# A change to a kernel

A Trainium2 kernel in raw Bass. Each change is traced through the code before it is run; then its result is given, and at the end why.

## The inputs

From the reference program:

~~~python
kernel_name = 'mk_flamingo_gated_d4_seqx_r8_c29ca9'
~~~

The reference program's inputs, by name, type and shape:

~~~text
x: float32 [16, 56, 256]
ctx_512: float32 [16, 1500, 64]
g_xattn: float32 [4]
g_ffn: float32 [4]
L0_xattn_Wq: float32 [256, 256]
L0_xattn_Wkv_expand: float32 [512, 64]
L0_xattn_Wout: float32 [256, 256]
L0_ffn_Wg: float32 [16, 256]
L0_ffn_W1: float32 [16, 176, 256]
L0_ffn_W2: float32 [16, 256, 176]
L0_ffn_W3: float32 [16, 176, 256]
L0_ffn_W1s: float32 [352, 256]
L0_ffn_W2s: float32 [256, 352]
L0_ffn_W3s: float32 [352, 256]
L1_xattn_Wq: float32 [2048, 256]
L1_xattn_w_kc_q: float32 [16, 128, 192]
L1_xattn_w_kc_kv: float32 [16, 128, 64]
L1_xattn_W_qr: float32 [16, 192, 64]
L1_xattn_W_kr: float32 [16, 64, 64]
L1_xattn_Wo: float32 [256, 2048]
L1_ffn_weight: float8_e4m3fn [256, 256]
L1_ffn_weight_scale: float32 []
L1_ffn_input_scale: bfloat16 []
L2_xattn_Wq: float32 [2048, 256]
L2_xattn_w_kc_q: float32 [16, 128, 192]
L2_xattn_w_kc_kv: float32 [16, 128, 64]
L2_xattn_W_qr: float32 [16, 192, 64]
L2_xattn_W_kr: float32 [16, 64, 64]
L2_xattn_Wo: float32 [256, 2048]
L2_ffn_router_w: float32 [256, 8]
L2_ffn_gate_w: float32 [8, 256, 512]
L2_ffn_up_w: float32 [8, 256, 512]
L2_ffn_down_w: float32 [8, 512, 256]
L3_xattn_Wq: float32 [2048, 256]
L3_xattn_w_kc_q: float32 [16, 128, 192]
L3_xattn_w_kc_kv: float32 [16, 128, 64]
L3_xattn_W_qr: float32 [16, 192, 64]
L3_xattn_W_kr: float32 [16, 64, 64]
L3_xattn_Wo: float32 [256, 2048]
L3_ffn_router_w: float32 [16, 256]
L3_ffn_expert_bias: float32 [16]
L3_ffn_gate_proj: float32 [16, 256, 224]
L3_ffn_up_proj: float32 [16, 256, 224]
L3_ffn_down_proj: float32 [16, 224, 256]
~~~

## The kernel

This version passes the check below. Parts that the changes do not touch are left out, as marked.

~~~python
from contextlib import ExitStack
import numpy as np
import concourse.bass as bass
from concourse import mybir
FP32 = mybir.dt.float32
F32R = mybir.dt.float32r
BF16 = mybir.dt.bfloat16
U8 = mybir.dt.uint8
I32 = mybir.dt.int32
ALU = mybir.AluOpType
ACT = mybir.ActivationFunctionType
AX = mybir.AxisListType
B, S, H, L, D = 16, 56, 256, 1500, 64
NH, K, CQ = 16, 128, 192
T = B * S
NT = T // 128
KC = H // 128
HALF = T // 2
NP = NH // 2
KP = 125
NC = L // KP
SB = 500
NS = L // SB
# ... lines 24 to 33 left out
class Count:
    def __init__(self, eng, sem):
        self.eng, self.sem, self.n = eng, sem, 0
# ... lines 37 to 39 left out
    def link(self, ins):
        self.mark(ins)
        self.eng.wait_ge(self.sem, self.n)
class Semaphores:
    EACH = 40
    def __init__(self, nc, stack):
        self.sets = [[stack.enter_context(nc.semaphore(f"set{i}_{n}")) for n in range(self.EACH)] for i in range(2)]
# ... lines 47 to 57 left out
class Stage:
    semaphores = None
    def __init__(self, nc, name):
        self.nc, self.name, self.stack, self.started = nc, name, ExitStack(), False
    def __enter__(self):
        self.stack.__enter__()
        return self
    def __exit__(self, *a):
        return self.stack.__exit__(*a)
    def sb(self, name, shape, dt=FP32):
        return self.stack.enter_context(self.nc.sbuf_tensor(f"{self.name}_{name}", shape, dt))
# ... lines 69 to 73 left out
def from_first(eng, steps, step):
    step(0, True)
    with eng.Fori(1, steps) as i:
        step(i, False)
def load_inputs(nc, G):
    with Stage(nc, "load") as st:
        loaded, k0_done, tanh_done = st.sem("loaded"), st.sem("k0_done"), st.sem("tanh_done")
        k0 = st.sb("k0", [128, T])
        with nc.Block() as block:
            @block.sync
            def _(sp):
                Stage.semaphores.clear_earlier(sp)
                for dst, src in ((G["x"][:, :, :], G["x_in"]), (G["ident"][:, :], G["ident_in"]),
                                 (G["v0"][:, :, :], G["ctx0N"]), (k0[0:64, :], G["ctx0T"]), (k0[64:128, :], G["ctx0T"]),
                                 (G["gate"][:, 0:4], G["g_xattn"].broadcast_to([128, 4])),
                                 (G["gate"][:, 4:8], G["g_ffn"].broadcast_to([128, 4]))):
# ... lines 90 to 98 left out
                dve.wait_ge(k0_done, 1)
                dve.tensor_tensor(G["k0"][:, 1, :], k0[:, :], G["k0"][:, 0, :].bitcast(FP32),
                                  ALU.subtract).then_inc(k0_done, 1)
class Rotation:
    def __init__(self, G, st):
        self.G = G
# ... lines 105 to 111 stand in the diff
        self.sin_n, self.cos_n, self.sum_n, self.turned, self.hi_t, self.lo_t = (
            st.sem(n) for n in ("sin_n", "cos_n", "sum_n", "turned", "hi_t", "lo_t"))
    def load_tables(self, sp):
        for dst, src in ((self.cosN, "cosN"), (self.sinN, "sinN")):
            sp.dma_start(dst[:, :], self.G[src]).then_inc(self.tables, 16)
    def load(self, sp, m, u, fresh):
        if not fresh:
            sp.wait_ge(self.sum_n, 2 * m - 2)
        sp.dma_start(self.cn[:, u], self.G["ctxN"][bass.ds(m * 2, 2)].rearrange("b p n -> p b n")
                     ).then_inc(self.in_n[u], 16)
    def store_values(self, sp, m):
# ... lines 123 to 133 stand in the diff
            pool.wait_ge(self.sum_n, 2 * m)
        pool.tensor_tensor(self.cm[:], self.cn[:, u], self.sinN[:, :].unsqueeze(1).broadcast_to([KP, 2, NC * D]),
                           ALU.mult).then_inc(self.sin_n, 1)
    def cosines(self, dve, m, u):
        dve.wait_ge(self.sin_n, m + 1)
        dve.tensor_tensor(self.cn[:, u], self.cn[:, u], self.cosN[:, :].unsqueeze(1).broadcast_to([KP, 2, NC * D]),
# ... lines 140 to 148 left out
            dve.tensor_tensor(cr[:, :, :, e], cn[:, :, :, e], cm[:, :, :, 1 - e], ALU.add).then_inc(self.sum_n, 1)
    def turn(self, pe, m, g, first):
        pe.wait_ge(self.sum_n, 2 * m + 2)
        if not first:
            pe.wait_ge(self.lo_t, 3 * m + g)
        for c in range(CG):
# ... lines 155 to 169 stand in the diff
        HD = H // NH
        if l == 0:
            shapes = {"wq": [HD, NH, H], "wk": [HD, NH, D], "wv": [HD, NH, D], "wo": [HD, NH, H]}
        else:
            shapes = {"wqr": [D, NH, CQ], "wkr": [D, NH, D], "wc": [K, NH, CQ] if l == 2 else [CQH, 2, NH, K],
                      "wq": [K, NH, H], "wv": [K, NH, D], "wo": [K, NH, H]}
        self.tiles = {n: st.sb(n, shape) for n, shape in shapes.items()}
        self.sources = {n: G[f"L{l}_{n}"] for n in shapes}
# ... lines 178 to 184 left out
def normalise(nc, G, name, W=None):
    x, xT, PS, ident = G["x"], G["xT"], G["PS"], G["ident"]
    with Stage(nc, name) as st:
# ... lines 188 to 193 left out
        with nc.Block() as block:
            @block.sync
            def _(sp):
                Stage.semaphores.clear_earlier(sp)
                if W:
                    W.load(sp, weights_in)
                    W.wait(sp, weights_in)
# ... lines 201 to 220 left out
            def _(act):
                act.wait_ge(var_ready, 1)
                act.activation(sd[:, :], ve[:, :], ACT.Sqrt).then_inc(sqrt_done, 1)
                for i in range(NT):
                    act.wait_ge(tr_done, i + 1)
                    act.activation(xT[:, :, 128 * i:128 * i + 128],
                                   PS[i][:, 0:256].rearrange("p (k n) -> p k n", k=KC), ACT.Copy).then_inc(copied, 1)
# ... lines 228 to 235 left out
def fold_small(nc, G, W, A, Bm):
    PS = G["PS"]
    wq, wk, wv, wo = (W[n] for n in ("wq", "wk", "wv", "wo"))
    with Stage(nc, "fold0") as st:
        a_ready, b_ready, a_done, b_done = (st.sem(n) for n in ("a_ready", "b_ready", "a_done", "b_done"))
        with nc.Block() as block:
# ... lines 242 to 260 left out
            def _(act):
                for g in range(4):
                    act.wait_ge(a_ready, g + 1)
                    act.activation(A[:, :, 4 * g:4 * g + 4, :],
                                   PS[g][:, :].rearrange("p (k h d) -> p k h d", k=KC, h=4),
                                   ACT.Copy).then_inc(a_done, 1)
# ... lines 267 to 272 left out
def fold_latent(nc, G, l, W, A, Bm, Q=None, N=None):
    PS = G["PS"]
    rotated = Q is not None
    wq, wqr, wkr, wv, wo, wc = (W[n] for n in ("wq", "wqr", "wkr", "wv", "wo", "wc"))
    with Stage(nc, f"fold{l}") as st:
# ... lines 278 to 282 left out
        with nc.Block() as block:
# ... lines 284 to 329 left out
            def _(act):
                for g in range(4):
                    act.wait_ge(n_ready, g + 1)
                    act.activation(Nn[:, :, 4 * g:4 * g + 4, :],
                                   PS[g][0:CQH, :].rearrange("p (c h d) -> p c h d", c=2, h=4),
                                   ACT.Copy).then_inc(n_done, 1)
                if rotated:
                    for h in range(NH):
                        act.wait_ge(a_ready, h + 1)
                        act.activation(Q[:, 0, h, :, :], PS[h % 4][:, 0:KC * CQ].rearrange("p (k q) -> p k q", k=KC),
                                       ACT.Copy).then_inc(a_high, 1)
                    return
                for g in range(2):
                    act.wait_ge(m_ready, g + 1)
                    act.activation(M[:, 8 * g:8 * g + 8, :], PS[g][:, :].rearrange("p (h d) -> p h d", h=8),
                                   ACT.Copy).then_inc(m_done, 1)
                for g in range(4):
                    act.wait_ge(a_ready, g + 1)
                    act.activation(A[:, :, 4 * g:4 * g + 4, :],
                                   PS[4 + g][:, :].rearrange("p (k h d) -> p k h d", k=KC, h=4),
                                   ACT.Copy).then_inc(a_done, 1)
# ... lines 351 to 362 left out
QUERY_GROUPS = [(2 * m + o, e) for m in range(NP // 2) for e in range(2) for o in range(2)]
def queries(nc, G, l, A, q_all, stored):
    PS, xT = G["PS"], G["xT"]
    with Stage(nc, f"q{l}") as st:
        q_ready, hi_done, lo_done = (st.sem(n) for n in ("q_ready", "hi_done", "lo_done"))
        groups = QUERY_GROUPS
        with nc.Block() as block:
            @block.tensor
            def _(pe):
                for n, (p, e) in enumerate(groups):
# ... lines 373 to 379 left out
            split_queries(block, PS, q_all, groups, q_ready, hi_done, lo_done)
            if stored:
                store_queries(block, G, q_all, groups, lo_done, st.sem("stored"))
# ... lines 383 to 386 left out
def store_queries(block, G, q_all, groups, lo_done, stored):
    @block.sync
    def _(sp):
        Stage.semaphores.clear_earlier(sp)
        store_groups(sp, G, q_all, groups, lo_done, stored)
def store_groups(sp, G, q_all, groups, lo_done, stored):
    for n in range(1, len(groups), 2):
        p, e = groups[n]
        sp.wait_ge(lo_done, 2 * n + 2)
        b0, c0 = B // 2 * e, 2 * (p - 1) * S
        sp.dma_start(G["q"][b0:b0 + B // 2, :, c0:c0 + 4 * S].rearrange("b p n -> p b n"),
                     q_all[:, b0:b0 + B // 2, 2 * (p - 1):2 * (p + 1), :].rearrange("p b h s -> p b (h s)").bitcast(FP32)
                     ).then_inc(stored, 16)
    sp.wait_ge(stored, 16 * (len(groups) // 2))
def split_queries(block, PS, q_all, groups, q_ready, hi_done, lo_done):
# ... lines 402 to 406 left out
    def _(act):
        for n, (p, e) in enumerate(groups):
            act.wait_ge(q_ready, n + 1)
            for odd in range(2):
                src, hi, _ = places(n, p, e, odd)
                act.activation(hi, src, ACT.Copy).then_inc(hi_done, 1)
    @block.vector
    def _(dve):
        for n, (p, e) in enumerate(groups):
            dve.wait_ge(hi_done, 2 * n + 2)
            for odd in range(2):
                src, hi, lo = places(n, p, e, odd)
                dve.tensor_tensor(lo, src, hi.bitcast(FP32), ALU.subtract).then_inc(lo_done, 1)
def rotated_queries(nc, G, Q, N, q_all):
    PS, xT = G["PS"], G["xT"]
    with Stage(nc, "q2") as st:
        cos, sin = st.sb("cos", [CQH, 2, S]), st.sb("sin", [CQH, 2, S])
        tc, ts = st.sb("tc", [CQH, 4, 2, HALF]), st.sb("ts", [CQH, 4, 2, HALF])
        xs = st.sb("xs", [128, 2, KC, T], F32R)
# ... lines 426 to 428 left out
        stored = st.sem("stored")
        units = [(p, e, odd) for p, e in QUERY_GROUPS for odd in range(2)]
        with nc.Block() as block:
            @block.sync
            def _(sp):
# ... lines 434 to 436 left out
                store_groups(sp, G, q_all, [(p, e) for p, e, odd in units if not odd], lo_done, stored)
# ... lines 438 to 474 left out
            def _(act):
                act.activation(xs[:, 0], xT[:, :, :], ACT.Copy).then_inc(x_high, 1)
                for g in range(len(units) // 2):
                    act.wait_ge(q_ready, 2 * g + 2)
                    for odd in range(2):
                        src, hi, _ = places(g, odd)
                        act.activation(hi, src, ACT.Copy).then_inc(hi_done, 1)
            @block.vector
            def _(dve):
                def lows(g):
                    dve.wait_ge(hi_done, 2 * g + 2)
                    for odd in range(2):
                        src, hi, lo = places(g, odd)
                        dve.tensor_tensor(lo, src, hi.bitcast(FP32), ALU.subtract).then_inc(lo_done, 1)
# ... lines 489 to 491 left out
                for u in range(len(units)):
# ... lines 493 to 495 left out
                    for c in range(2):
                        src = PS[4 + u % 2 * 2 + c][0:CQH, 0:HALF].rearrange("p (b s) -> p b s", s=S)
                        for dst, tab in ((tc[:, u % 4, c, :], cos[:, c, :]), (ts[:, u % 4, 1 - c, :], sin[:, 1 - c, :])):
                            dve.tensor_tensor(dst.rearrange("p (b s) -> p b s", s=S), src,
                                              tab.unsqueeze(1).broadcast_to([CQH, B // 2, S]),
# ... lines 501 to 510 left out
def attend_short(nc, G, q_all, ctxT):
    PS, ident, k0, v0 = G["PS"], G["ident"], G["k0"], G["v0"]
    SCALE = float(H // NH) ** -0.5
    W0 = 4 * 128
    LAST = B // 2 - 1
    with Stage(nc, "att0") as st:
        mask = st.sb("mask", [128, NT, S])
        pw = st.sb("p", [128, 2, (NT - 1) * S + 128])
        pT = st.sb("pT", [S, 2, T])
# ... lines 520 to 524 left out
        mask_in, s_ready, masked, maxed, centred, exp_done, summed, inverted = (
            st.sem(n) for n in ("mask_in", "s_ready", "masked", "maxed", "centred", "exp_done", "summed", "inverted"))
        t_ready, t_copied, o_ready, o_scaled, c_ready, c_copied, placed = (
            st.sem(n) for n in ("t_ready", "t_copied", "o_ready", "o_scaled", "c_ready", "c_copied", "placed"))
        rot = Rotation(G, st)
        def pairs(eng, step):
# ... lines 531 to 537 stand in the diff
                Stage.semaphores.clear_earlier(sp)
                sp.dma_start(mask[:, :, :], G["mask0"]).then_inc(mask_in, 16)
                rot.load_tables(sp)
                def step(i, m, u, first, fresh):
                    rot.load(sp, m, u, fresh)
# ... lines 543 to 553 stand in the diff
                    for s in range(2):
                        if not first:
                            pe.wait_ge(masked, 2 * m + s - 1)
                        q = q_all[:, 2 * m + s].rearrange("p h s -> p (h s)")
                        for t in range(NT):
                            for part in range(2):
# ... lines 560 to 563 left out
                def step(m):
# ... lines 565 to 574 left out
                    if not first:
                        rot.turn(pe, m - 1, 0, m == 1)
# ... lines 577 to 585 left out
                    if not first:
                        rot.turn(pe, m - 1, 1, False)
                    if m < LAST:
                        scores(m + 1, False)
                    if not first:
                        rot.turn(pe, m - 1, 2, False)
# ... lines 592 to 603 left out
                for g in range(3):
                    rot.turn(pe, LAST, g, False)
            @block.vector
            def _(dve):
                dve.wait_ge(mask_in, 16)
                dve.wait_ge(rot.tables, 32)
                def step(i, m, u, first, fresh):
                    for s in range(2):
# ... lines 612 to 618 left out
                        dve.tensor_tensor(p[s], p[s], mx[:, s, :].unsqueeze(2).broadcast_to([128, NT, S]),
                                          ALU.subtract).then_inc(centred, 1)
                    rot.cosines(dve, m, u)
                    for s in range(2):
                        n = 2 * m + s + 1
                        dve.wait_ge(exp_done, n)
                        dve.tensor_reduce(rs[:, s, :], p[s], AX.X, ALU.add).then_inc(summed, 1)
# ... lines 626 to 632 stand in the diff
                        dve.wait_ge(o_ready, n)
                        dve.tensor_tensor(oc[:, s, 0:NT, :], PS[4 + s][:, 0:NT * D].rearrange("p (t d) -> p t d", t=NT),
# ... lines 635 to 647 stand in the diff
                    for s in range(2):
                        act.wait_ge(centred, 2 * m + s + 1)
                        act.activation(p[s], p[s], ACT.Exp, scale=SCALE).then_inc(exp_done, 1)
                    for s in range(2):
                        for g, (a, z) in enumerate(((0, W0), (W0, T))):
                            act.wait_ge(t_ready, 2 * (2 * m + s) + g + 1)
# ... lines 654 to 660 stand in the diff
                        act.wait_ge(c_ready, 2 * m + s + 1)
                        for odd in range(2):
# ... lines 663 to 669 stand in the diff
                pool.memset(pw[:, :, NT * S:], 0.0).then_inc(pad_done, 1)
                pool.wait_ge(rot.tables, 32)
                def place(m):
                    for s in range(2):
                        pool.wait_ge(c_copied, 2 * (2 * m + s) + 2)
                        for odd in range(2):
                            place_context(pool, ctxT, cT[:, s], (2 * m + s) * S, odd, placed)
                            pool.wait_ge(placed, 2 * (2 * m + s) + odd + 1)
                def step(i, m, u, first, fresh):
                    rot.sines(pool, i, m, u, first)
                    if not first:
                        pool.wait_ge(rot.sin_n, m + 1)
                        place(m - 1)
                pairs(pool, step)
                place(LAST)
def copy_context(act, bank, cT, odd, c_copied):
    n = (NT + 1 - odd) // 2
    tiles = cT.rearrange("p h s -> p (h s)").rearrange("p (t r) -> p t r", r=128)
    act.activation(tiles[:, odd:NT:2, :], bank[64 * odd:64 * odd + D, 0:128 * n].rearrange("p (t r) -> p t r", r=128),
                   ACT.Copy).then_inc(c_copied, 1)
def place_context(pool, ctxT, cT, at, odd, placed):
    pool.tensor_copy(ctxT[64 * odd:64 * odd + 64, :, bass.ds(at, S)],
                     cT.rearrange("p (h two) s -> p two h s", two=2)[:, odd]).then_inc(placed, 1)
def attend_long(nc, G, l, ctxT):
    PS = G["PS"]
    with Stage(nc, f"att{l}") as st:
        kh, kl = st.sb("kh", [128, 4, L], F32R), st.sb("kl", [D + 1, 2, L], F32R)
# ... lines 697 to 699 left out
        two, acc, one = st.sb("two", [KP, 3, 2, HALF]), st.sb("acc", [KP, 2, 2, HALF]), st.sb("one", [KP, 64])
        top, nm = st.sb("top", [128, 2, NT, NS]), st.sb("nm", [128, 2, NT])
# ... lines 702 to 714 left out
        def emit(eng, batch):
            for s in range(4):
                batch(s, s, 2)
            with eng.Fori(1, B // 4 - 1) as i:
                for s in range(4):
                    batch(s, i * 4 + s, 2)
            for s in range(4):
                batch(s, B - 4 + s, min(2, 3 - s))
# ... lines 723 to 726 left out
        def known(n, least):
            return isinstance(n, int) and n < least
# ... lines 729 to 732 left out
        with nc.Block() as block:
            @block.sync
            def _(sp):
                Stage.semaphores.clear_earlier(sp)
                def load_heads(b):
                    s = b % 4
                    for half in range(2):
                        sp.dma_start(kh[64 * half:64 * half + 64, s, :].bitcast(FP32),
                                     G["kvt_hi"][b * D:b * D + D, :]).then_inc(qk_in[s], 16)
                    sp.dma_start(q[:, s, :].bitcast(FP32), G["q"][b]).then_inc(qk_in[s], 16)
                def load_rest(b):
                    s = b % 2
                    sp.dma_start(qm[0:D, s, :].bitcast(FP32), G["q"][b][0:D, :]).then_inc(kl_in[s], 16)
                    sp.dma_start(kl[0:D, s, :].bitcast(FP32), G["kvt_lo"][b * D:b * D + D, :]).then_inc(kl_in[s], 16)
# ... lines 747 to 760 left out
                def scales(b):
# ... lines 762 to 768 left out
                    for e in range(2):
                        sp.dma_start(rsb[64 * e:64 * e + 64, s, :],
                                     G["rs"][2 * b + e:2 * b + e + 1, :].broadcast_to([64, HALF])).then_inc(rs_in[s], 16)
# ... lines 772 to 792 left out
            def _(pe):
# ... lines 794 to 805 left out
                def top_scores(s, b, n):
# ... lines 807 to 813 left out
                    pe.matmul(PS[6 + (PIECES * s + n) % 2][:, 0:SB], q[:, s, 128 * t:128 * t + 128],
                              kh[:, s, SB * c:SB * c + SB], start=True, stop=True).then_inc(mx_ready, 1)
# ... lines 816 to 857 left out
                emit(pe, batch)
# ... lines 859 to 861 left out
                sums([acc[:, 1], two[:, 1], two[:, 2]])
            @block.vector
            def _(dve):
                def tops(s, b, n):
                    dve.wait_ge(mx_ready, PIECES * b + n + 1)
                    dve.tensor_reduce(top[:, s % 2, n // NS, n % NS:n % NS + 1], PS[6 + (PIECES * s + n) % 2][:, 0:SB],
                                      AX.X, ALU.max).then_inc(mx_done, 1)
                def shift(s, b):
                    dve.wait_ge(mx_done, PIECES * b + PIECES)
                    dve.tensor_reduce(nm[:, s % 2, :], top[:, s % 2], AX.X, ALU.max, negate=True).then_inc(nm_ready, 1)
                def pair(b, p):
# ... lines 873 to 878 left out
                    dve.tensor_tensor(two[:, p % 3], ex[:, a], ex[:, a + 1], ALU.add).then_inc(paired, 1)
# ... lines 880 to 900 left out
                emit(dve, batch)
# ... lines 902 to 909 left out
            def _(act):
# ... lines 911 to 918 left out
                def numerators(s, b):
# ... lines 920 to 922 left out
                    act.activation(cu[:, s % 2, :], PS[WEIGHED][:, 0:HALF], ACT.Copy).then_inc(cu_done, 1)
                def row_sums(b):
# ... lines 925 to 927 left out
                    act.activation(sm[:, :], PS[SUMMED][:, 0:HALF], ACT.Copy).then_inc(sm_done, 1)
                def high(s, b):
# ... lines 930 to 932 left out
                    act.activation(nmh[:, s % 2, :], PS[6 + (PIECES * s + PIECES) % 2][0:NT, 0:128],
                                   ACT.Copy).then_inc(high_done, 1)
# ... lines 935 to 945 left out
                emit(act, batch)
            @block.gpsimd
            def _(pool):
# ... lines 949 to 951 left out
                def gather(b, n):
# ... lines 953 to 958 left out
                    pool.tensor_tensor(a, two[:, 0] if n == 1 else a, two[:, n % 3], ALU.add).then_inc(gathered, 1)
# ... lines 960 to 971 left out
def project_out(nc, G, l, Bm, ctxT):
    PS, x = G["PS"], G["x"]
    with Stage(nc, f"out{l}") as st:
        o_ready, x_done = st.sem("o_ready"), st.sem("x_done")
        with nc.Block() as block:
            @block.sync
            def _(sp):
                Stage.semaphores.clear_earlier(sp)
                if l == 0:
                    sp.wait_ge(G["kvn_out"], B // 2 * 16)
                    sp.wait_ge(G["kvt_out"], B // 2 * 32)
            @block.tensor
            def _(pe):
                for t in range(NT):
                    for h in range(NP):
                        last = pe.matmul(PS[t][:, 0:H], ctxT[:, h, 128 * t:128 * t + 128], Bm[:, h, :],
                                         start=h == 0, stop=h == NP - 1)
                    last.then_inc(o_ready, 1)
            @block.vector
            def _(dve):
                for t in range(NT):
# ... lines 993 to 999 stand in the diff
        bias = st.sb("bias", [128, E])
        lg, e, key = st.sb("lg", [128, NT, E]), st.sb("e", [128, NT, E]), st.sb("key", [128, NT, E])
        gt, eq = st.sb("gt", [128, NT, E * E]), st.sb("eq", [128, NT, E * E])
        rank, z = st.sb("rank", [128, NT, E]), st.sb("z", [128, NT])
        comb, combT = st.sb("comb", [128, NT, rows]), st.sb("combT", [rows, T])
        in_w, lg_ready, to_exp, exp_done, chain, comb_ready, tr_ready, tr_copied, stored = (
            st.sem(n) for n in ("in_w", "lg_ready", "to_exp", "exp_done", "chain", "comb_ready", "tr_ready",
                                "tr_copied", "stored"))
        loads = [(wr[:, :, :], G[f"L{l}_router"]), (tie[:, :], G[f"tie{E}"])]
        if kind == "renormalised":
            loads.append((bias[:, :], G["L3_bias"].broadcast_to([128, E])))
        with nc.Block() as block:
            @block.sync
            def _(sp):
                Stage.semaphores.clear_earlier(sp)
# ... lines 1015 to 1022 stand in the diff
                pe.wait_ge(in_w, 16 * len(loads))
                for t in range(NT):
                    for k in range(KC):
                        last = pe.matmul(PS[0][:, t * E:t * E + E], xT[:, k, 128 * t:128 * t + 128], wr[:, k, :],
                                         start=k == 0, stop=k == KC - 1)
                last.then_inc(lg_ready, 1)
                pe.wait_ge(comb_ready, 1)
                for t in range(NT):
                    last = pe.transpose(PS[1 + t // 4][0:rows, t % 4 * 128:t % 4 * 128 + 128], comb[:, t, :],
# ... lines 1032 to 1035 left out
            def _(act):
                act.wait_ge(to_exp, 1)
                act.activation(e[:, :, :], (lg if kind == "sigmoid" else e)[:, :, :], ACT.Exp,
                               scale=-1.0 if kind == "sigmoid" else 1.0).then_inc(exp_done, 1)
                for g, (a, b) in enumerate(((0, 512), (512, T))):
                    act.wait_ge(tr_ready, g + 1)
                    act.activation(combT[:, a:b], PS[1 + g][0:rows, 0:b - a], ACT.Copy).then_inc(tr_copied, 1)
            @block.vector
            def _(dve):
# ... lines 1045 to 1047 left out
                logits = PS[0][:, 0:NT * E].rearrange("p (t e) -> p t e", t=NT)
                wide = [128, NT, E]
                if kind == "renormalised":
                    c.link(dve.tensor_tensor(lg[:, :, :], logits, bias[:, :].unsqueeze(1).broadcast_to(wide), ALU.add))
                else:
                    c.link(dve.tensor_copy(lg[:, :, :], logits))
                if kind == "sigmoid":
# ... lines 1055 to 1059 left out
                else:
                    c.link(dve.tensor_reduce(z[:, :], lg[:, :, :], AX.X, ALU.max))
                    dve.tensor_tensor(e[:, :, :], lg[:, :, :], z[:, :].unsqueeze(2).broadcast_to(wide),
                                      ALU.subtract).then_inc(to_exp, 1)
                    values = lg
                for t in range(NT):
                    other = values[:, t, :].unsqueeze(1).broadcast_to([128, E, E])
                    own = values[:, t, :].unsqueeze(2).broadcast_to([128, E, E])
                    c.mark(dve.tensor_tensor(gt[:, t, :].rearrange("p (a b) -> p a b", a=E), other, own, ALU.is_gt))
                    c.mark(dve.tensor_tensor(eq[:, t, :].rearrange("p (a b) -> p a b", a=E), other, own, ALU.is_equal))
                dve.wait_ge(chain, c.n)
                c.link(dve.tensor_tensor(eq[:, :, :], eq[:, :, :], tie[:, :].unsqueeze(1).broadcast_to([128, NT, E * E]),
                                         ALU.mult))
                c.link(dve.tensor_tensor(gt[:, :, :], gt[:, :, :], eq[:, :, :], ALU.add))
                c.link(dve.tensor_reduce(rank[:, :, :], gt[:, :, :].rearrange("p t (a b) -> p t a b", a=E), AX.X,
                                         ALU.add))
                c.link(dve.tensor_scalar(rank[:, :, :], rank[:, :, :], float(top), None, ALU.is_lt))
                if rows > E:
                    c.link(dve.memset(comb[:, :, E:E + 2], 1.0))
                    c.link(dve.memset(comb[:, :, E + 2:rows], 0.0))
                if kind != "sigmoid":
                    dve.wait_ge(exp_done, 1)
                if kind == "sigmoid":
                    dve.tensor_tensor(comb[:, :, 0:E], e[:, :, :], rank[:, :, :], ALU.mult).then_inc(comb_ready, 1)
                    return
                c.link(dve.tensor_tensor(key[:, :, :], e[:, :, :], rank[:, :, :], ALU.mult))
                over = e if kind == "softmax" else key
                c.link(dve.tensor_reduce(z[:, :], over[:, :, :], AX.X, ALU.add))
# ... lines 1088 to 1094 stand in the diff
    with Stage(nc, f"moe{l}") as st:
        raw = st.sb("raw", [128, 2, GU + H])
        w = st.sb("w", [128, 2, 2, GU + H], F32R)
        xs = st.sb("xs", [128, 2, KC, T], F32R)
        cb = st.sb("cb", [128, 2, T])
        sg, sc, hf = st.sb("sg", [128, 2, HALF]), st.sb("sc", [128, 2, HALF]), st.sb("hf", [128, 2, HALF])
        h = st.sb("h", [128, 2, 2, 2, HALF], F32R)
        oT = st.sb("oT", [128, KC, T])
        w_in = [st.sem(f"w_in{s}") for s in range(2)]
        cb_in = [st.sem(f"cb_in{s}") for s in range(2)]
# ... lines 1105 to 1110 left out
        w_dram = G[f"L{l}_experts"]
        def emit(eng, chunk):
            chunk(0, 0, True, True)
            chunk(0, 1, False, True)
            done = (chunks - 1) // 2
            with eng.Fori(1, done) as i:
                for s in range(2):
                    chunk(i, s, False, True)
            for c in range(2 * done, chunks):
                chunk(done, c % 2, False, c < chunks - 1)
        def following(i, s):
            return (i, 1) if s == 0 else (i + 1, 0)
        with nc.Block() as block:
# ... lines 1124 to 1139 stand in the diff
            @block.tensor
            def _(pe):
                def up(c, s, e):
                    for m in range(2):
                        n = 0
                        for k in range(KC):
# ... lines 1146 to 1163 left out
                def chunk(i, s, first, more):
                    c = 2 * i + s
                    pe.wait_ge(gu_split, c + 1)
                    for e in range(2):
                        if not first:
                            pe.wait_ge(h_made, 2 * (c - 1) + e + 1)
                        up(c, s, e)
                        if not first:
                            down(c - 1, 1 - s, e, isinstance(i, int) and c == 1, False)
                pe.wait_ge(x_split, 1)
                emit(pe, chunk)
                for e in range(2):
                    down(chunks - 1, (chunks - 1) % 2, e, False, True)
# ... lines 1177 to 1186 left out
            def _(act):
                def gu_part(i, s):
                    act.wait_ge(w_in[s], i * 16 + 16)
                    act.activation(w[:, s, 0, 0:GU], raw[:, s, 0:GU], ACT.Copy).then_inc(gu_high, 1)
                def d_part(i, s):
                    act.activation(w[:, s, 0, GU:], raw[:, s, GU:], ACT.Copy).then_inc(d_high, 1)
                def chunk(i, s, first, more):
                    c = 2 * i + s
                    for e in range(2):
                        n = 2 * c + e
                        act.wait_ge(gu_ready, n + 1)
                        act.activation(sg[:, e, :], PS[2 * e][:, 0:HALF], ACT.Silu).then_inc(silu_done, 1)
                        if more and e == 0:
                            gu_part(*following(i, s))
                        if more and e == 1:
                            if not first:
                                act.wait_ge(d_done, c)
                            d_part(*following(i, s))
                        act.wait_ge(h_made, n + 1)
                        act.activation(h[:, s, 0, e, :], hf[:, e, :], ACT.Copy).then_inc(h_high, 1)
                gu_part(0, 0)
                act.activation(xs[:, 0], xT[:, :, :], ACT.Copy).then_inc(x_high, 1)
                d_part(0, 0)
                emit(act, chunk)
                act.wait_ge(d_done, chunks)
                for e in range(2):
                    act.activation(oT[:, 0, HALF * e:HALF * e + HALF], PS[4 + e][:, 0:HALF],
                                   ACT.Copy).then_inc(o_copied, 1)
# ... lines 1215 to 1221 stand in the diff
                        pool.tensor_tensor(sc[:, e, :], sg[:, e, :], cb[:, s, HALF * e:HALF * e + HALF],
                                           ALU.mult).then_inc(comb_done, 1)
                emit(pool, chunk)
            @block.vector
            def _(dve):
                def gu_part(c, s):
                    dve.wait_ge(gu_high, c + 1)
                    dve.tensor_tensor(w[:, s, 1, 0:GU], raw[:, s, 0:GU], w[:, s, 0, 0:GU].bitcast(FP32),
                                      ALU.subtract).then_inc(gu_split, 1)
                def d_part(c, s):
                    dve.wait_ge(d_high, c + 1)
                    dve.tensor_tensor(w[:, s, 1, GU:], raw[:, s, GU:], w[:, s, 0, GU:].bitcast(FP32),
                                      ALU.subtract).then_inc(d_split, 1)
                def chunk(i, s, first, more):
                    c = 2 * i + s
                    for e in range(2):
                        n = 2 * c + e
                        dve.wait_ge(comb_done, n + 1)
                        dve.tensor_tensor(hf[:, e, :], PS[2 * e + 1][:, 0:HALF], sc[:, e, :],
                                          ALU.mult).then_inc(h_made, 1)
                        if more:
                            (gu_part if e == 0 else d_part)(c + 1, 1 - s)
                        dve.wait_ge(h_high, n + 1)
                        dve.tensor_tensor(h[:, s, 1, e, :], hf[:, e, :], h[:, s, 0, e, :].bitcast(FP32),
                                          ALU.subtract).then_inc(h_split, 1)
# ... lines 1247 to 1250 left out
                emit(dve, chunk)
                dve.wait_ge(d_done, chunks)
# ... lines 1253 to 1258 left out
def quantised_linear(nc, G, W):
    PS, xT, x = G["PS"], G["xT"], G["x"]
    with Stage(nc, "fp8") as st:
# ... lines 1262 to 1265 left out
        y, step, q = st.sb("y", [128, KC, T]), st.sb("step", [128, KC, T]), st.sb("q", [128, KC, T], BF16)
        weights_in, in_w, chain, w_ready, q_ready, o_ready, x_done = (
            st.sem(n) for n in ("weights_in", "in_w", "chain", "w_ready", "q_ready", "o_ready", "x_done"))
        with nc.Block() as block:
            @block.sync
            def _(sp):
                Stage.semaphores.clear_earlier(sp)
                sp.dma_start(w8[:, :, :], G["L1_w8"]).then_inc(in_w, 16)
                sp.dma_start(s16[:, :], G["L1_in_scale"].broadcast_to([128, 1])).then_inc(in_w, 16)
                sp.dma_start(ws[:, :], G["L1_w_scale"].broadcast_to([128, 1])).then_inc(in_w, 16)
                W.load(sp, weights_in)
                W.wait(sp, weights_in)
# ... lines 1278 to 1320 left out
    0: (16, 4, "softmax", 19, 176),
    2: (8, 1, "sigmoid", 8, 512),
    3: (16, 4, "renormalised", 16, 224),
}
CHUNKS = {0: 25, 2: 32, 3: 28}
def program(nc, G, out):
# ... lines 1327 to 1333 stand in the diff
        G["rs"] = nc.dram_tensor("rs_rows", [2 * B, HALF], FP32, kind="Internal").ap()
        G["q"] = nc.dram_tensor("q_rows", [B, 128, NH * S], FP32, kind="Internal").ap()
        G["x"], G["xT"] = sb("x", [128, NT, H]), sb("xT", [128, KC, T])
        G["ident"], G["gate"], G["tanh"] = sb("ident", [128, 128]), sb("gate", [128, 8]), sb("tanh", [128, 8])
        G["PS"] = Banks(stack.enter_context(nc.psum_tensor("banks", [128, 8 * 512], FP32)))
        Stage.semaphores = Semaphores(nc, stack)
        G["kvn_out"], G["kvt_out"] = (stack.enter_context(nc.semaphore(n)) for n in ("kvn_out", "kvt_out"))
        for l in range(4):
            attention(nc, G, l)
        feed_forward(nc, G, 3, None)
        with Stage(nc, "store") as st:
            stored = st.sem("stored")
            with nc.Block() as block:
                @block.sync
                def _(sp):
                    Stage.semaphores.clear_earlier(sp)
                    sp.dma_start(out, G["x"][:, :, :]).then_inc(stored, 16)
                    sp.wait_ge(stored, 16)
def feed_forward(nc, G, l, W):
    normalise(nc, G, f"normf{l}")
    if l == 1:
        quantised_linear(nc, G, W)
# ... lines 1356 to 1363 stand in the diff
        if l == 0:
            G["k0"], G["v0"] = keep.sb("k0", [128, 2, T], F32R), keep.sb("v0", [S, B, D])
            load_inputs(nc, G)
        with Stage(nc, f"mats{l}") as st:
            if l == 2:
# ... lines 1369 to 1371 left out
            with Stage(nc, f"weights{l}") as weights:
                W = FoldWeights(G, weights, l)
                if l:
                    feed_forward(nc, G, l - 1, W)
                normalise(nc, G, f"norma{l}", None if l else W)
                if l == 0:
                    fold_small(nc, G, W, A, Bm)
                elif l == 2:
                    fold_latent(nc, G, l, W, None, Bm, Q, N)
                else:
                    fold_latent(nc, G, l, W, A, Bm)
# ... lines 1383 to 1387 left out
            if l == 0:
                with Stage(nc, f"ctx{l}") as ctx:
                    ctxT = ctx.sb("ctxT", [128, NP, T])
                    attend_short(nc, G, q_all, ctxT)
                    project_out(nc, G, l, Bm, ctxT)
        if l:
            with Stage(nc, f"ctx{l}") as st:
                ctxT = st.sb("ctxT", [128, NP, T])
# ... lines 1396 to 1403 left out
def laid_out(i):
# ... lines 1405 to 1408 left out
    cos, sin = rope_tables(L, D)
    cosq, sinq = rope_tables(S, CQ)
    a = {
        "x_in": c(i["x"].reshape(NT, 128, H).transpose(1, 0, 2)),
        "ctxN": by_key(ctx),
        "cosN": by_key(np.broadcast_to(cos, (B, L, D)))[0], "sinN": by_key(np.broadcast_to(np.roll(sin, D // 2, axis=1), (B, L, D)))[0],
        "cosQ": c(cosq.T.reshape(2, CQH, S).transpose(1, 0, 2)), "sinQ": c(sinq.T.reshape(2, CQH, S).transpose(1, 0, 2)),
        "ctx0T": c(ctx[:, :S].transpose(2, 0, 1).reshape(D, T)), "ctx0N": c(ctx[:, :S].transpose(1, 0, 2)),
# ... lines 1417 to 1419 left out
    row = np.arange(NH * S).reshape(NT, 128).T % S
    a["mask0"] = np.where(np.arange(S) <= row[:, :, None], 0.0, np.finfo(np.float32).min).astype(np.float32)
    for E in (8, 16):
        a[f"tie{E}"] = c(np.broadcast_to((np.arange(E)[None, :] < np.arange(E)[:, None]).astype(np.float32)
                                         .reshape(1, E * E), (128, E * E)))
# ... lines 1425 to 1429 left out
    a["L0_wo"] = c(i["L0_xattn_Wout"].T.reshape(NH, HD, H).transpose(1, 0, 2))
    for l in (1, 2, 3):
        w = {n: i[f"L{l}_xattn_{n}"] for n in ("Wq", "w_kc_q", "w_kc_kv", "W_qr", "W_kr", "Wo")}
        a[f"L{l}_wq"] = c(w["Wq"].reshape(NH, K, H).transpose(1, 0, 2))
        a[f"L{l}_wqr"] = c(w["W_qr"].transpose(2, 0, 1))
        a[f"L{l}_wkr"] = c(w["W_kr"].transpose(2, 0, 1))
        a[f"L{l}_wv"] = c(w["w_kc_kv"].transpose(1, 0, 2))
        a[f"L{l}_wo"] = c(w["Wo"].T.reshape(NH, K, H).transpose(1, 0, 2))
        if l == 2:
            a["L2_wc"] = c(w["w_kc_q"].transpose(1, 0, 2))
        else:
            a[f"L{l}_wc"] = c(w["w_kc_q"].reshape(NH, K, 2, CQH).transpose(3, 2, 0, 1))
    def expert_chunks(gate, up, down, chunks):
        pad = [(0, chunks * 128 - gate.shape[0]), (0, 0)]
        gate, up, down = (np.pad(m, pad) for m in (gate, up, down))
        def stationary(m):
            return m.reshape(chunks, 128, KC, 128).transpose(0, 3, 2, 1).reshape(chunks * 128, KC * 128)
        return c(np.concatenate([stationary(gate), stationary(up), down], axis=1))
    a["L0_experts"] = expert_chunks(
        np.concatenate([i["L0_ffn_W1"].reshape(-1, H), i["L0_ffn_W1s"]]),
        np.concatenate([i["L0_ffn_W3"].reshape(-1, H), i["L0_ffn_W3s"]]),
        np.concatenate([i["L0_ffn_W2"].transpose(0, 2, 1).reshape(-1, H), i["L0_ffn_W2s"].T]), CHUNKS[0])
    for l, (g, u, d) in {2: ("gate_w", "up_w", "down_w"), 3: ("gate_proj", "up_proj", "down_proj")}.items():
        a[f"L{l}_experts"] = expert_chunks(i[f"L{l}_ffn_{g}"].transpose(0, 2, 1).reshape(-1, H),
                                           i[f"L{l}_ffn_{u}"].transpose(0, 2, 1).reshape(-1, H),
                                           i[f"L{l}_ffn_{d}"].reshape(-1, H), CHUNKS[l])
    def router(w):
        return c(w.reshape(KC, 128, -1).transpose(1, 0, 2))
    a["L0_router"], a["L2_router"] = router(i["L0_ffn_Wg"].T), router(i["L2_ffn_router_w"])
    a["L3_router"], a["L3_bias"] = router(i["L3_ffn_router_w"].T), c(i["L3_ffn_expert_bias"].reshape(1, -1))
    a["L1_w8"] = c(i["L1_ffn_weight"].view(np.uint8).T.reshape(KC, 128, H).transpose(1, 0, 2))
# ... lines 1461 to 1463 left out
def kernel(**inputs):
# ... lines 1465 to 1467 left out
    arrays, G = {}, {}
    for name, a in laid_out({k: np.asarray(v) for k, v in inputs.items()}).items():
        arrays[f"{name}_dram"] = a
        G[name] = nc.dram_tensor(f"{name}_dram", a.shape, mybir.dt.from_np(a.dtype), kind="ExternalInput").ap()
    out = nc.dram_tensor("out_dram", (128, NT, H), FP32, kind="ExternalOutput").ap()
# ... lines 1473 to 1475 left out
~~~

## The check

Each version is built for the chip and then run in the instruction-level simulator with its race detector on. The run must end, and the outputs must be finite and agree with the reference within bounds. A version can fail by a data race, a semaphore race, a deadlock, NaN or inf, wrong values, a read of memory that it has not written, or a refusal by the build. The simulator fills memory that was never written with NaN and refuses most reads of bytes that still belong to an earlier tile.

## Change 1, to the kernel above

~~~diff
--- before.py
+++ after.py
@@ -105,7 +105,7 @@
         self.cosN, self.sinN = st.sb("cosN", [KP, NC * D]), st.sb("sinN", [KP, NC * D])
         self.cn, self.cm = st.sb("cn", [KP, 2, 2, NC * D]), st.sb("cm", [KP, 2, NC * D])
         self.cr = st.sb("cr", [KP, NC, 2, D])
-        self.hi, self.lo = st.sb("hi", [128, L], F32R), st.sb("lo", [128, L], F32R)
+        self.hi, self.lo = st.sb("hi", [128, 2, L], F32R), st.sb("lo", [128, 2, L], F32R)
         self.out_n, self.out_t = G["kvn_out"], G["kvt_out"]
         self.tables = st.sem("tables")
         self.in_n = [st.sem(f"in_n{u}") for u in range(2)]
@@ -123,11 +123,11 @@
         sp.wait_ge(self.sum_n, 2 * m + 2)
         sp.dma_start(self.G["kvn"][bass.ds(m, 1)].rearrange("m p n -> (m p) n"),
                      self.cr[:].rearrange("p c b d -> p (c b d)")).then_inc(self.out_n, 16)
-    def store_turned(self, sp, m):
+    def store_turned(self, sp, m, u):
         sp.wait_ge(self.lo_t, 3 * m + 3)
         rows = bass.ds(m * 128, 128)
-        sp.dma_start(self.G["kvt_hi"][rows, :], self.hi[:, :].bitcast(FP32)).then_inc(self.out_t, 16)
-        sp.dma_start(self.G["kvt_lo"][rows, :], self.lo[:, :].bitcast(FP32)).then_inc(self.out_t, 16)
+        sp.dma_start(self.G["kvt_hi"][rows, :], self.hi[:, u, :].bitcast(FP32)).then_inc(self.out_t, 16)
+        sp.dma_start(self.G["kvt_lo"][rows, :], self.lo[:, u, :].bitcast(FP32)).then_inc(self.out_t, 16)
     def sines(self, pool, i, m, u, first):
         pool.wait_ge(self.in_n[u], i * 16 + 16)
         if not first:
@@ -155,15 +155,15 @@
             last = pe.transpose(self.G["PS"][7][:, KP * c:KP * c + KP],
                                 self.cr[:, CG * g + c].rearrange("p b d -> p (b d)"), self.G["ident"][0:KP, 0:KP])
         last.then_inc(self.turned, 1)
-    def turned_highs(self, act, m, g, first):
-        if not first and g == 0:
-            act.wait_ge(self.out_t, 32 * m)
+    def turned_highs(self, act, m, u, g):
+        if g == 0 and not (isinstance(m, int) and m < 2):
+            act.wait_ge(self.out_t, 32 * m - 32)
         act.wait_ge(self.turned, 3 * m + g + 1)
-        act.activation(self.hi[:, SB * g:SB * g + SB], self.G["PS"][7][:, 0:SB], ACT.Copy).then_inc(self.hi_t, 1)
-    def turned_lows(self, dve, m, g):
+        act.activation(self.hi[:, u, SB * g:SB * g + SB], self.G["PS"][7][:, 0:SB], ACT.Copy).then_inc(self.hi_t, 1)
+    def turned_lows(self, dve, m, u, g):
         dve.wait_ge(self.hi_t, 3 * m + g + 1)
         o = slice(SB * g, SB * g + SB)
-        dve.tensor_tensor(self.lo[:, o], self.G["PS"][7][:, 0:SB], self.hi[:, o].bitcast(FP32),
+        dve.tensor_tensor(self.lo[:, u, o], self.G["PS"][7][:, 0:SB], self.hi[:, u, o].bitcast(FP32),
                           ALU.subtract).then_inc(self.lo_t, 1)
 class FoldWeights:
     def __init__(self, G, st, l):
@@ -531,7 +531,10 @@
             def two(i, first):
                 for u in range(2):
                     step(i, 2 * i + u, u, first and u == 0, first)
-            from_first(eng, B // 4, two)
+            two(0, True)
+            two(1, False)
+            with eng.Fori(2, B // 4) as i:
+                two(i, False)
         with nc.Block() as block:
             @block.sync
             def _(sp):
@@ -543,11 +546,11 @@
                     if not first:
                         rot.store_values(sp, m - 1)
                     if not fresh:
-                        rot.store_turned(sp, m - 2)
+                        rot.store_turned(sp, m - 2, u)
                 pairs(sp, step)
                 rot.store_values(sp, LAST)
                 for u in range(2):
-                    rot.store_turned(sp, LAST - 1 + u)
+                    rot.store_turned(sp, LAST - 1 + u, u)
             @block.tensor
             def _(pe):
                 def scores(m, first):
@@ -626,7 +629,7 @@
                         dve.wait_ge(summed, n)
                         dve.reciprocal(rs[:, s, :], rs[:, s, :]).then_inc(inverted, 1)
                     if not first:
-                        rot.turned_lows(dve, m - 1, 0)
+                        rot.turned_lows(dve, m - 1, 1 - u, 0)
                     for s in range(2):
                         n = 2 * m + s + 1
                         dve.wait_ge(inverted, n)
@@ -635,13 +638,13 @@
                                           rs[:, s, :].unsqueeze(2).broadcast_to([128, NT, D]),
                                           ALU.mult).then_inc(o_scaled, 1)
                     if not first:
-                        rot.turned_lows(dve, m - 1, 1)
+                        rot.turned_lows(dve, m - 1, 1 - u, 1)
                     rot.sums(dve, m, u, first)
                     if not first:
-                        rot.turned_lows(dve, m - 1, 2)
+                        rot.turned_lows(dve, m - 1, 1 - u, 2)
                 pairs(dve, step)
                 for g in range(3):
-                    rot.turned_lows(dve, LAST, g)
+                    rot.turned_lows(dve, LAST, 1, g)
             @block.scalar
             def _(act):
                 def step(i, m, u, first, fresh):
@@ -654,7 +657,7 @@
                             act.activation(pT[:, s, a:z], PS[2 + g][0:S, 0:z - a], ACT.Copy).then_inc(t_copied, 1)
                     if not first:
                         for g in range(3):
-                            rot.turned_highs(act, m - 1, g, fresh)
+                            rot.turned_highs(act, m - 1, 1 - u, g)
                     for s in range(2):
                         if not first:
                             act.wait_ge(placed, 4 * m)
@@ -663,7 +666,7 @@
                             copy_context(act, PS[6], cT[:, s], odd, c_copied)
                 pairs(act, step)
                 for g in range(3):
-                    rot.turned_highs(act, LAST, g, False)
+                    rot.turned_highs(act, LAST, 1, g)
             @block.gpsimd
             def _(pool):
                 pool.memset(oc[:, :, NT, :], 0.0).then_inc(pad_done, 1)
@@ -993,7 +996,7 @@
                     dve.wait_ge(o_ready, t + 1)
                     dve.scalar_tensor_tensor(x[:, t, :], PS[t][:, 0:H], G["tanh"][:, l:l + 1], x[:, t, :],
                                              ALU.mult, ALU.add).then_inc(x_done, 1)
-def route(nc, G, l, E, top, kind, rows, groups_per_expert):
+def route(nc, G, l, E, top, kind, rows):
     PS, xT, ident = G["PS"], G["xT"], G["ident"]
     with Stage(nc, f"route{l}") as st:
         wr, tie = st.sb("wr", [128, KC, E]), st.sb("tie", [128, E * E])
@@ -1015,8 +1018,7 @@
                 for dst, src in loads:
                     sp.dma_start(dst, src).then_inc(in_w, 16)
                 sp.wait_ge(tr_copied, 2)
-                sp.dma_start(G["comb"][0:rows * groups_per_expert, :].rearrange("(e g) n -> e g n", e=rows),
-                             combT[:, :].unsqueeze(1).broadcast_to([rows, groups_per_expert, T])).then_inc(stored, 16)
+                sp.dma_start(G["comb"][0:rows, :], combT[:, :]).then_inc(stored, 16)
                 sp.wait_ge(stored, 16)
             @block.tensor
             def _(pe):
@@ -1088,7 +1090,7 @@
                 c.link(dve.reciprocal(z[:, :], z[:, :]))
                 dve.tensor_tensor(comb[:, :, 0:E], key[:, :, :], z[:, :].unsqueeze(2).broadcast_to(wide),
                                   ALU.mult).then_inc(comb_ready, 1)
-def experts(nc, G, l, chunks, group_rows, W):
+def experts(nc, G, l, chunks, group_rows, groups_per_expert, W):
     PS, xT, x, ident = G["PS"], G["xT"], G["x"], G["ident"]
     GU = 2 * KC * 128
     groups = 128 // group_rows
@@ -1124,16 +1126,20 @@
             @block.sync
             def _(sp):
                 Stage.semaphores.clear_earlier(sp)
-                def chunk(i, s, first, more):
-                    c = 2 * i + s
-                    if not isinstance(i, int) or i:
+                def weights_of(c, s):
+                    of = [(c * groups + g) // groups_per_expert for g in range(groups)]
+                    cut = of.count(of[0]) * group_rows
+                    cut = cut if cut < 128 else 64
+                    for e, a, z in ((of[0], 0, cut), (of[-1], cut, 128)):
+                        sp.dma_start(cb[a:z, s, :], G["comb"][e:e + 1, :].broadcast_to([z - a, T])).then_inc(cb_in[s], 16)
+                for c in range(chunks):
+                    s = c % 2
+                    if c >= 2:
                         sp.wait_ge(d_split, c - 1)
-                    sp.dma_start(raw[:, s, :], w_dram[bass.ds(c * 128, 128), :]).then_inc(w_in[s], 16)
-                    if not isinstance(i, int) or i:
+                    sp.dma_start(raw[:, s, :], w_dram[c * 128:c * 128 + 128, :]).then_inc(w_in[s], 16)
+                    if c >= 2:
                         sp.wait_ge(comb_done, 2 * c - 2)
-                    sp.dma_start(cb[:, s, :], G["comb"][bass.ds(c * groups, groups), :].unsqueeze(1)
-                                 .broadcast_to([groups, group_rows, T])).then_inc(cb_in[s], 16)
-                emit(sp, chunk)
+                    weights_of(c, s)
                 if W:
                     W.load(sp, weights_in)
                     W.wait(sp, weights_in)
@@ -1215,7 +1221,7 @@
             @block.gpsimd
             def _(pool):
                 def chunk(i, s, first, more):
-                    pool.wait_ge(cb_in[s], i * 16 + 16)
+                    pool.wait_ge(cb_in[s], i * 32 + 32)
                     for e in range(2):
                         n = 2 * (2 * i + s) + e
                         pool.wait_ge(silu_done, n + 1)
@@ -1327,7 +1333,7 @@
     with ExitStack() as stack:
         def sb(name, shape, dt=FP32):
             return stack.enter_context(nc.sbuf_tensor(name, shape, dt))
-        G["comb"] = nc.dram_tensor("comb_rows", [19 * 11, T], FP32, kind="Internal").ap()
+        G["comb"] = nc.dram_tensor("comb_rows", [19, T], FP32, kind="Internal").ap()
         G["kvt_hi"] = nc.dram_tensor("kvt_hi", [B * D, L], FP32, kind="Internal").ap()
         G["kvt_lo"] = nc.dram_tensor("kvt_lo", [B * D, L], FP32, kind="Internal").ap()
         G["kvn"] = nc.dram_tensor("kvn", [B // 2, KP, NC * 2 * D], FP32, kind="Internal").ap()
@@ -1356,8 +1362,8 @@
     else:
         E, top, kind, rows, width = MOE[l]
         group_rows = np.gcd(width, 128).item()
-        route(nc, G, l, E, top, kind, rows, width // group_rows)
-        experts(nc, G, l, CHUNKS[l], group_rows, W)
+        route(nc, G, l, E, top, kind, rows)
+        experts(nc, G, l, CHUNKS[l], group_rows, width // group_rows, W)
 def attention(nc, G, l):
     with Stage(nc, f"keep{l}") as keep:
         Bm = keep.sb("B", [128, NP, H])
~~~

### Trace

1. Hunks in order.
- `Rotation`: `hi` and `lo` become `[128, 2, L]`, which adds 6000 B per partition each.
- `store_turned` takes `u` and reads slot `u`. `out_t` still gets 16 + 16 per call.
- `turned_highs` takes `u`. Its wait becomes `out_t >= 32 * m - 32`, skipped for integer `m < 2`. `turned_lows` takes `u`. Both still use PSUM bank 7.
- `pairs`: trips 0 and 1 are written out, then `Fori(2, B // 4)`.
- SP, DVE and ACT call sites in `attend_short` pass `u`, `1 - u`, or the constant 1.
- `route` stores `combT` once to `G["comb"][0:rows]`.
- `experts`: the SP loop is plain Python and makes two `cb` loads per chunk. Pool waits for `i * 32 + 32`.
- `G["comb"]` shrinks to `[19, T]`, and the calls are adjusted.

2. Slot parity. B = 16, so `LAST` = 7 and m runs 0..7 with `m = 2 * i + u`. SP at step m calls `store_turned(sp, m - 2, u)`, and m - 2 has the parity of m. ACT and DVE turn m - 1 into slot `1 - u`, the parity of m - 1. The tail turns 7 into slot 1, and SP stores 6 from slot 0 and 7 from slot 1. All agree. Operands keep their engines and dtypes, and the partition dimension is still dim 0.

3. Peeled loop. `two(0, True)` gives m = 0, 1. `two(1, False)` gives m = 2, 3 with `first` false and `fresh` false. `Fori(2, 4)` gives m = 4..7. The integer test matters only where turn index 1 is met at m = 2: integer, below 2, wait skipped. At m = 3 the index is 2: wait for 32. At m = 4 the index is an expression equal to 3: wait for 64. Step counts are unchanged.

4. Does the arithmetic of the `out_t` wait name the right store? Turn t overwrites the slot last held by turn t - 2. Stores 0..t-2 are t - 1 stores of 32, so 32t - 32 is their sum. As a count it matches. `lo` is covered through `hi_t`, which follows that ACT wait.

5. Can other increments supply that count? For t = 2 the wait is `out_t >= 32`, meant for store 0 (two DMAs, 16 each). Store 1 raises the same semaphore. SP issues store 1 at its step 3, after `sp.wait_ge(self.sum_n, 2 * m + 2)` in `store_values(sp, 2)`, where the value is 6, and `sp.wait_ge(self.lo_t, 3 * m + 3)`, where the value is 6. DVE reaches `lo_t` = 6 at the end of its step 2, with `turned_lows(dve, m - 1, 1 - u, 2)` for turn 1. None of that depends on turn 2, whose highs ACT reaches only in step 3. So store 1 may be in flight before ACT's wait passes.

6. Does anything make store 0 finish before store 1 is issued? SP's printed code in this path waits on `sum_n` and `lo_t`, never on `out_t`. `lo_t` = 6 needs the highs of turn 1, and for integer m = 1 the `out_t` wait is skipped. `sum_n` = 6 needs sums 0..2. The lines of `sums` before its add are left out, but the semaphore that frees `cr` from its store is `out_n`; `out_t` belongs to `hi` and `lo`. In the printed lines, nothing that leads to store 1 follows the landing of store 0.

7. Does the common SP queue order them? The Trainium skill's DMA page says completion is not FIFO per issuing engine. It also says that two DMAs in flight which share one semaphore can let a wait pass before the earlier has fully landed, and asks for one semaphore per in-flight slot. Here four DMAs (hi and lo of stores 0 and 1) can be in flight with 64 increments possible and a wait for 32. Store 1's hi and lo alone could meet it, or 31 from store 0 and 1 from store 1. ACT would then write `hi[:, 0, ...]` while store 0 still reads it.

8. Was that so before the change? The old wait was `32 * m` for turn m, and store m could not be issued until `lo_t` reached 3m + 3, after that wait. All increments that could exist at the wait were needed by it. The second slot removes exactly this property. Several of the kernel's other double-buffered DMA streams use a semaphore per slot: `in_n{u}`, `w_in{s}`, `cb_in{s}`.

9. A middle trip in the loop. For t = 5 the wait is 128, meant for stores 0..3. Store 4 needs `lo_t` = 15, which needs the highs of turn 4, which waited for 96. Store 3 need not be complete, so the same ambiguity recurs. The last, t = 7, waits for 192 while store 6 may be in flight. The final `kvt_out` wait for `B // 2 * 32` = 256 takes every increment and is sound.

10. Space: 12000 B more. Visible tiles alive in `att0`, assuming A and q_all stay allocated: x, xT, ident, gate and tanh 14912; B, k0, v0 19456; A 8192; q_all 57344; ctxT 28672; mask, p, pT 12448; oc and cT about 11264; tables, cn, cm, cr 30720; hi and lo 24000. That is 207008 B against about 212992 B. Small tiles in left-out lines add little if they are only `mx` and `rs`. It appears to fit, though not provably.

11. `comb` indexing. Layer 0: width 176, `group_rows` 16, 11 groups per expert, 8 groups per chunk. Chunk 0 is all expert 0, so the cut of 128 becomes 64, and both halves load row 0. Chunk 1 holds groups 8..15, three of expert 0, so the cut is 48. Chunk 24 holds groups 192..199, giving 17 and 18, inside 19 rows. Layer 2: one group, expert c // 4, at most 7. Layer 3: 4 groups per chunk, 7 per expert, last 111 // 7 = 15. Eight groups never span three experts of 11, nor four groups three of 7. `route` writes all those rows and waits `stored` before its block ends. The source form matches the `G["rs"]` broadcast.

12. `cb` counts. Two DMAs of 16 per slot visit give 32, and Pool waits `i * 32 + 32`. The next visit to the slot waits `comb_done` 2c - 2, after Pool consumed chunk c - 2, so no later increment can help an earlier wait. This closes. The `raw` waits keep the values `c - 1` from c = 2 on.

13. Weighing: routing, parity and the peeled loop hold. Space is tight but seems adequate. The fault met first is the wait on `out_t` at turn 2, which increments of store 0 or store 1 can both meet. It exists by order, whatever the timing. The overwritten slot read by a store is its consequence. A run whose stores happen to land early would still give right values, so the race detector is expected to report it, as a semaphore race in `attend_short`.

Verdict before the run: it fails with a semaphore race (chance of passing: 17 in 100).

### Result

The version failed with a semaphore race.

~~~text
SemaphoreRace: Activation (I-1704) waits for semaphore $181 kvt_out >= 32, which can be met by SP (I-474) (incremented it to 16), SP (I-475) (incremented it to 32) and also by SP (I-481) (incremented it to 48), SP (I-482) (incremented it to 64): on hardware the wait may pass after either.
~~~

## Trying a fix

Step 5 found this: Activation's wait `kvt_out >= 32` guards turn 2. SP I-474 and I-475 are store 0, reaching 16 and 32; I-481 and I-482 are store 1, reaching 48 and 64. A repair must give each slot its own semaphore.

~~~diff
--- before.py
+++ after.py
@@ -127,6 +127,6 @@
         sp.wait_ge(self.lo_t, 3 * m + 3)
         rows = bass.ds(m * 128, 128)
-        sp.dma_start(self.G["kvt_hi"][rows, :], self.hi[:, u, :].bitcast(FP32)).then_inc(self.out_t, 16)
-        sp.dma_start(self.G["kvt_lo"][rows, :], self.lo[:, u, :].bitcast(FP32)).then_inc(self.out_t, 16)
+        sp.dma_start(self.G["kvt_hi"][rows, :], self.hi[:, u, :].bitcast(FP32)).then_inc(self.out_t[u], 16)
+        sp.dma_start(self.G["kvt_lo"][rows, :], self.lo[:, u, :].bitcast(FP32)).then_inc(self.out_t[u], 16)
     def sines(self, pool, i, m, u, first):
         pool.wait_ge(self.in_n[u], i * 16 + 16)
@@ -158,5 +158,5 @@
     def turned_highs(self, act, m, u, g):
         if g == 0 and not (isinstance(m, int) and m < 2):
-            act.wait_ge(self.out_t, 32 * m - 32)
+            act.wait_ge(self.out_t[u], 16 * (m - u))
         act.wait_ge(self.turned, 3 * m + g + 1)
         act.activation(self.hi[:, u, SB * g:SB * g + SB], self.G["PS"][7][:, 0:SB], ACT.Copy).then_inc(self.hi_t, 1)
@@ -983,5 +983,6 @@
                 if l == 0:
                     sp.wait_ge(G["kvn_out"], B // 2 * 16)
-                    sp.wait_ge(G["kvt_out"], B // 2 * 32)
+                    for out_t in G["kvt_out"]:
+                        sp.wait_ge(out_t, B // 4 * 32)
             @block.tensor
             def _(pe):
@@ -1344,5 +1345,6 @@
         G["PS"] = Banks(stack.enter_context(nc.psum_tensor("banks", [128, 8 * 512], FP32)))
         Stage.semaphores = Semaphores(nc, stack)
-        G["kvn_out"], G["kvt_out"] = (stack.enter_context(nc.semaphore(n)) for n in ("kvn_out", "kvt_out"))
+        G["kvn_out"], *G["kvt_out"] = (stack.enter_context(nc.semaphore(n))
+                                       for n in ("kvn_out", "kvt_out0", "kvt_out1"))
         for l in range(4):
             attention(nc, G, l)
~~~

Turn t in slot u now waits for 16 * (t - u), the 32 of each earlier store from that slot. The slot's next store needs `lo_t` from turn t, so its increments follow the wait. Each slot makes four stores, so `project_out` waits for 128 twice. The risks are a left-out use of `kvt_out`, one more semaphore, and a fault later in the changed expert loads; their counts and rows agree on paper. Chance of passing: 88 in 100.

The patched version passed the check.

The patched version passed in the simulator, and it was not run on a chip. The patch cures the fault: both slots and their overlap stay, at the cost of one more semaphore. "A repair must give each slot its own semaphore" is too strong. SP could instead wait on `out_t` for each store to land before issuing the next, at the cost of the overlap between stores. The expert-load hunks passed with the rest, and no run tested them alone.

## Why change 1 failed

The rule comes from the message: a wait that different increments can meet is refused. An increment that a wait for DMAs did not count is safe only when it is ordered after the wait or after the increments that the wait counted. Before the change the first order held for the single slot. On a chip `hi[:, 0]`, then `lo[:, 0]`, could be overwritten while store 0 still reads them; not run.

The trace in hindsight. Steps 5 to 7 decided it, and they hold: 32 wanted, 64 possible, and no order between the landings of stores 0 and 1.

Step 3 is false in "matters only where turn index 1 is met at m = 2": the test also skips turn 0 at m = 1, whose wait would be 32 * 0 - 32 = -32.

Steps 6 and 10 leaned on left-out lines (`sums`, small tiles). The message confirms the missing order. The patched version keeps the same enlarged `hi` and `lo`, which settles space, and the same routing and `cb` hunks, which settles steps 11 and 12 in the simulator.

To carry over. When a single buffer with outgoing DMAs becomes two slots, check whether each increment that the relaxed wait does not count is ordered after the wait or after the increments it counts. If one is ordered after neither, two cures are to give the slots separate semaphores, with each wait and the final drain recounted per slot, or to order the later stores after the landing of the earlier ones and give up their overlap.
